# A change to a kernel

A Trainium2 kernel in raw Bass. Each change is traced through the code before it is run; then its result is given, and at the end why.

## The inputs

From the reference program:

~~~python
kernel_name = 'mk_adaln_d2_jaxref_r4_5ddfe7'
~~~

The reference program's inputs, by name, type and shape:

~~~text
L0_attn_x: float32 [16, 512, 256]
L0_attn_Wk: float32 [256, 256]
L0_attn_Wq: float32 [256, 256]
L0_attn_Wv: float32 [256, 256]
L0_attn_Wu: float32 [256, 256]
L0_attn_kln_w: float32 [16]
L0_attn_kln_b: float32 [16]
L0_attn_qln_w: float32 [16]
L0_attn_qln_b: float32 [16]
L0_ffn_w1_w: float32 [1024, 256]
L0_ffn_w1_s: float32 [1024]
L0_ffn_w2_w: float32 [1024, 256]
L0_ffn_w2_s: float32 [1024]
L0_ffn_h1_w: float32 [1024, 1024]
L0_ffn_h1_s: float32 [1024]
L0_ffn_h2_w: float32 [1024, 1024]
L0_ffn_h2_s: float32 [1024]
L0_ffn_w3_w: float32 [256, 1024]
L0_ffn_w3_s: float32 [256]
L0_c: float32 [16, 256]
L0_wmod: float32 [256, 1536]
L1_attn_W_in: float32 [256, 1024]
L1_attn_W_xproj: float32 [512, 96]
L1_attn_W_dt: float32 [64, 512]
L1_attn_b_dt: float32 [512]
L1_attn_A_log: float32 [512, 16]
L1_attn_D: float32 [512]
L1_attn_W_out: float32 [512, 256]
L1_ffn_weight: float32 [256, 256]
L1_ffn_bias: float32 [256]
L1_c: float32 [16, 256]
L1_wmod: float32 [256, 1536]
~~~

## The kernel

This version passes the check below. Parts that the changes do not touch are left out, as marked.

~~~python
from collections import namedtuple
from contextlib import ExitStack
import numpy as np
import concourse.bass as bass
from concourse import mybir
F32 = mybir.dt.float32
F32R = mybir.dt.float32r
I32 = mybir.dt.int32
ALU = mybir.AluOpType
ACT = mybir.ActivationFunctionType
AX = mybir.AxisListType
P = 128
D = 256
DC = D // P
T = 512
TT = T // P
HEADS = 16
HS = D // HEADS
HC = P // HS
HID = 1024
HM = HID // P
DI = 512
IM = DI // P
NS = 16
RANK = 64
FT = HM // 2 + 2 * HM + D // P
LN_EXP = "natural_log_exp_and_others"
BC2 = RANK + 2 * NS
QB = 32
BIG = 1.0e30
LN_EPS = 1e-5
QUADS = 4
# ... lines 33 to 36 left out
SA, CA, GA, SB, CB, GB = (DC * i for i in range(6))
Norm = namedtuple("Norm", "number outs")
Pass = namedtuple("Pass", "b att fin pre ffn nxt first before")
def build(nc, a, y_fm, x2_store=None):
    B = a["x_fm"].shape[0] - 1
    ctx = ExitStack()
    with ctx:
        def sb(name, shape, dt=F32):
            return ctx.enter_context(nc.sbuf_tensor(name, shape, dt))
        def sem(name):
            s = ctx.enter_context(nc.semaphore(name))
            sems.append(s)
            return s
        sems = []
        ident = sb("ident", [P, P])
        mean_mat = sb("mean_mat", [P, P])
        head_mat = sb("head_mat", [P, P])
        sum_sel = sb("sum_sel", [P, P])
        ident_r = sb("ident_r", [P, P], mybir.dt.bfloat16)
        causal_r = sb("causal_r", [P, P], mybir.dt.bfloat16)
        wqk = sb("wqk", [P, DC, 2 * D])
        wv = sb("wv", [P, DC, D])
        wu = sb("wu", [P, QUADS, D])
        win = sb("win", [P, DC, 2 * DI])
        wxp = sb("wxp", [P, IM, P])
        wdt = sb("wdt", [P, DI])
        wout = sb("wout", [P, IM, D])
        wdq = sb("wdq", [P, DC, D])
        bc_sel = sb("bc_sel", [P, 2 * NS], F32R)
        s1 = sb("s1", [P, HM])
        s2 = sb("s2", [P, HM])
        sh1 = sb("sh1", [P, HM])
        sh2 = sb("sh2", [P, HM])
        s3 = sb("s3", [P, DC])
        ffb = sb("ffb", [P, DC])
        bdt_neg = sb("bdt_neg", [P, IM])
        a_neg = sb("a_neg", [P, IM, NS])
        d_skip = sb("d_skip", [P, IM])
        qkw = sb("qkw", [P, 8])
        eps = sb("eps", [P, 1])
        mod = [sb("mod0", [P, 6 * DC, B + 1]), sb("mod1", [P, 6 * DC, B])]
# ... lines 78 to 83 left out
        xn = sb("xn", [P, DC, T])
        xa = sb("xa", [P, DC, T])
        xb = sb("xb", [P, DC, T])
# ... lines 87 to 96 left out
        ln_x = sb("ln_x", [P, DC, T])
# ... lines 98 to 104 left out
        b_rows = sb("b_rows", [P, 2, T])
        hb = sb("hb", [P, 8, T])
        def part(at, *dims):
            n = int(np.prod(dims))
            v = room[:, at - REST:at - REST + n] if at >= REST else kept[:, at:at + n]
            if len(dims) == 1:
                return v
            names = "abcd"[:len(dims)]
            kw = {names[i]: dims[i] for i in range(1, len(dims))}
            return v.rearrange(f"p ({' '.join(names)}) -> p {' '.join(names)}", **kw)
        REST = 7168
# ... lines 116 to 120 left out
        q_ver = part(REST + 2048, 2, DC, T)
        probs = [part(REST + 4096 + G_AT[i], 4, G_WIDTH[i]) for i in range(3)]
        v_pad = part(REST + 9216, TT, HEADS, 32)
        row_max = part(REST + 11264, 2, TT, P)
        o_sb = part(REST + 12288, QUADS, T)
        qk_sq = part(REST + 18432, 2, T)
        qk_rs = [xp[:, 2, :], xp[:, 3, :]] + [part(REST + 14336, 2, T)[:, i, :] for i in range(2)]
        next_log = qk_sq[:, 0, :]
        o_log = part(REST + 14336, T)
        PAIR = 2 * D // QB
        q_y, q_p, q_t1, q_t2, = (part(REST + 16384 + 512 * i, PAIR, QB) for i in range(4))
        z_s = part(REST + 16384, IM, T)
        xd_rows = part(REST + 18432, 2, PAIR, QB)
        x_dbl = part(REST + 15360, T)
        xd_t = part(REST + 18432, DC, T)
        h_parts = [v[:, 0:DC, :] for v in hid_b]
        gate = ln_x
        full = [ln_s[:, 0, :], ln_s[:, 1, :], h_ln[:, 0, :], h_ln[:, 1, :]]
        q_am = sb("q_am", [P, PAIR])
        q_sc = sb("q_sc", [P, PAIR])
        bc_parts = sb("bc_parts", [P, T], F32R)
# ... lines 142 to 148 stand in the diff
        mod_ready = sem("mod_ready")
        ln_mean, ln_cent, ln_sq, ln_var, ln_log, ln_rstd, ln_norm, ln_out = (
            sem(n) for n in ("ln_mean", "ln_cent", "ln_sq", "ln_var", "ln_log", "ln_rstd", "ln_norm", "ln_out"))
        f_mean, f_cent, f_sq, f_var, f_log, f_rstd, f_norm = (
            sem(n) for n in ("f_mean", "f_cent", "f_sq", "f_var", "f_log", "f_rstd", "f_norm"))
        next_mod, next_mean_done, next_cent, next_sq, next_var_done, next_ln, next_rstd_ready, next_norm = (
            sem(n) for n in ("next_mod", "next_mean_done", "next_cent", "next_sq", "next_var_done", "next_ln", "next_rstd_ready", "next_norm"))
        qk_done, v_done, qk_squared, qk_summed, qk_logged, qk_rstd_ready, v_copied, qk_normed = (
            sem(n) for n in ("qk_done", "v_done", "qk_squared", "qk_summed", "qk_logged", "qk_rstd_ready", "v_copied", "qk_normed"))
        pads_clear, ones_set, ver_even, ver_odd = (sem(n) for n in ("pads_clear", "ones_set", "ver_even", "ver_odd"))
        s_done, max_ready, max_turned, q_shifted, st_done, exp_done, p_masked, pv_done = (
            sem(n) for n in ("s_done", "max_ready", "max_turned", "q_shifted", "st_done", "exp_done", "p_masked", "pv_done"))
        o_copied, o_summed, o_logged, o_inverted, o_normed, att_out, att_added = (
            sem(n) for n in ("o_copied", "o_summed", "o_logged", "o_inverted", "o_normed", "att_out", "att_added"))
        w_loaded = [sem(f"w_loaded{i}") for i in range(3)]
        raw_loaded = [sem(f"raw_loaded{i}") for i in range(2)]
        hi_stored = [sem(f"hi_stored{i}") for i in range(3)]
        stage_loaded = [sem(f"stage_loaded{i}") for i in range(3)]
        w_rounded, w_split, w_measured, flag_turned = (sem(n) for n in ("w_rounded", "w_split", "w_measured", "flag_turned"))
        up_done, gate_ready, gated_up, up_rounded, mid_done, gelu_done, hid_split, ffn_added = (
            sem(n) for n in ("up_done", "gate_ready", "gated_up", "up_rounded", "mid_done", "gelu_done", "hid_split", "ffn_added"))
        h_rounded, h_split, att_in = (sem(n) for n in ("h_rounded", "h_split", "att_in"))
        xp_done, xp_copied, xd_done, xd_copied, xd_split, dt_done, dt_min, dt_exp, dt_log, dt_ready, u_ready, acc_init = (
            sem(n) for n in ("xp_done", "xp_copied", "xd_done", "xd_copied", "xd_split", "dt_done", "dt_min", "dt_exp", "dt_log",
                             "dt_ready", "u_ready", "acc_init"))
        b_spread, c_spread, a_ready, b_ready, scanned, y_ready, acc_done = (
            sem(n) for n in ("b_spread", "c_spread", "a_ready", "b_ready", "scanned", "y_ready", "acc_done"))
        tail_cols, tail_b, tail_c, tail_a, tail_u, tail_scanned, tail_y, tail_acc = (
            sem(n) for n in ("tail_cols", "tail_b", "tail_c", "tail_a", "tail_u", "tail_scanned", "tail_y", "tail_acc"))
        head_b, head_c, head_a, head_u, head_scanned, head_y, head_acc = (
            sem(n) for n in ("head_b", "head_c", "head_a", "head_u", "head_scanned", "head_y", "head_acc"))
        b_by_pool, b_copied = sem("b_by_pool"), sem("b_copied")
        tail_copied, tail_by_pool, head_copied, head_by_pool = (
            sem(n) for n in ("tail_copied", "tail_by_pool", "head_copied", "head_by_pool"))
        z_done, z_copied, z_ready, gated, out_done, out_added = (
            sem(n) for n in ("z_done", "z_copied", "z_ready", "gated", "out_done", "out_added"))
# ... lines 185 to 193 left out
        def bcast_c(v, n=DC):
            return v[:, None, :].to_broadcast([P, n, T])
# ... lines 196 to 215 left out
        def act_rstd(act, k, bk):
# ... lines 217 to 219 left out
            act.activation(bank(bk), ln_s[:, 0, :], ACT.Exp, scale=-0.5).then_inc(ln_rstd, 1)
        def act_affine(act, dst, k, m, scale, shift):
            act.wait_ge(ln_norm, k.number)
            for c in range(DC):
                act.activation(dst[:, c, :], ln_x[:, c, :], ACT.Identity, bias=m[:, shift + c:shift + c + 1],
                               scale=m[:, scale + c:scale + c + 1]).then_inc(ln_out, 1)
        QN = 13
        Q_POOL = (3, 12)
        def quant(eng, rows, G, own, n, i):
            y, p2, t1, t2 = (v[:, 0:G, :] for v in (q_y, q_p, q_t1, q_t2))
            if n + i > 0:
                eng.wait_ge(own, n + i)
            if i == 0:
                ins = eng.tensor_reduce(q_am[:, 0:G], rows, AX.X, ALU.max, apply_absolute_value=True)
            elif i == 1:
                ins = eng.tensor_scalar(q_sc[:, 0:G], q_am[:, 0:G], 1.0 / 7.5, 1e-30, ALU.mult, ALU.max)
            elif i == 2:
                ins = eng.reciprocal(q_am[:, 0:G], q_sc[:, 0:G])
            elif i == 3:
                ins = eng.tensor_tensor(y, rows, q_am[:, 0:G, None].to_broadcast([P, G, QB]), ALU.mult)
            elif i == 4:
                ins = eng.tensor_scalar(p2.bitcast(I32), y.bitcast(I32), 0x7F800000, None, ALU.bitwise_and)
            elif i == 5:
                ins = eng.tensor_scalar(p2, p2, 1.0, None, ALU.max)
            elif i == 6:
                ins = eng.scalar_tensor_tensor(t1, p2, 1.5 * 2.0 ** 20, y, ALU.mult, ALU.add)
            elif i == 7:
                ins = eng.scalar_tensor_tensor(t1, p2, -1.5 * 2.0 ** 20, t1, ALU.mult, ALU.add)
            elif i == 8:
                ins = eng.tensor_tensor(t2, t1, y, ALU.subtract)
            elif i == 9:
                ins = eng.scalar_tensor_tensor(t2, t2, 16.0, p2, ALU.mult, ALU.is_ge)
            elif i == 10:
                ins = eng.scalar_tensor_tensor(t2, t2, 0.125, p2, ALU.mult, ALU.mult)
            elif i == 11:
                ins = eng.tensor_tensor(t1, t1, t2, ALU.subtract)
# ... lines 256 to 370 stand in the diff
        QK_BANK = (6, 7, 6, 7)
        stage = part(0, 3, HM * P)
        def split_sync(sp):
            for t in range(FT + 1):
                if t < FT:
# ... lines 376 to 381 stand in the diff
                    sp.dma_start(w_hi[r], wring[:, r % 3, :].bitcast(F32)).then_inc(hi_stored[r % 3], 16)
            for i in range(3):
                sp.wait_ge(hi_stored[i], 16 * len(range(i, FT, 3)))
        def split_act(act, t):
            if t < FT:
# ... lines 387 to 390 left out
                act.activation(wring[:, t % 3, :], stage[:, t % 3, :], ACT.Copy).then_inc(w_rounded, 1)
        def split_dve(dve, t):
            if t < FT:
                dve.wait_ge(w_rounded, t + 1)
                dve.tensor_tensor(stage[:, t % 3, :], stage[:, t % 3, :], wring[:, t % 3, :].bitcast(F32), ALU.subtract).then_inc(w_split, 1)
                dve.wait_ge(w_split, t + 1)
                dve.tensor_reduce(rest_max[:, t:t + 1], stage[:, t % 3, :], AX.X, ALU.max,
# ... lines 398 to 401 left out
        def find_flag():
            with nc.Block() as block:
                @block.vector
                def _(dve):
                    dve.wait_ge(w_measured, FT)
                    dve.tensor_reduce(rest_col[:, :], rest_max[:, :], AX.X, ALU.max).then_inc(w_measured, 1)
                    dve.wait_ge(flag_turned, 1)
                    dve.tensor_reduce(rest_one[:, :], bank(0)[0:1, 0:P], AX.X, ALU.max).then_inc(w_measured, 1)
                    dve.wait_ge(w_measured, FT + 2)
                    dve.tensor_scalar(rest_flag[:, :], rest_one[:, :], 0.0, None, ALU.is_gt).then_inc(w_measured, 1)
                    dve.wait_ge(w_measured, FT + 3)
                @block.tensor
                def _(pe):
                    pe.wait_ge(w_measured, FT + 1)
                    pe.transpose(bank(0)[0:1, 0:P], rest_col[:, :], ident[:, :]).then_inc(flag_turned, 1)
# ... lines 417 to 502 left out
        def sync_pass(sp, p):
            b, att, fin, pre, ffn, nxt, first = p.b, p.att, p.fin, p.pre, p.ffn, p.nxt, p.first
            since, k_pre, k_fin, k_ffn = counting(p)
            if first:
# ... lines 507 to 512 stand in the diff
            if ffn:
                sp.wait_ge(att_added, since(att_added, DC))
                sp.wait_ge(rotated, since(rotated, 0))
                sp.dma_start(xn[:, :, :], a["x_fm"][b + 1]).then_inc(x_loaded, 16)
# ... lines 517 to 525 left out
        def finish(sp, p):
            since = counting(p)[0]
            if p.ffn:
                sp.wait_ge(x_loaded, since(x_loaded, 16))
            if p.fin:
                sp.wait_ge(stored, since(stored, 16))
        def gpsimd_pass(pool, p):
            b, att, fin, pre, ffn, nxt, first = p.b, p.att, p.fin, p.pre, p.ffn, p.nxt, p.first
            since, k_pre, k_fin, k_ffn = counting(p)
            def clear():
# ... lines 536 to 538 left out
                if att:
# ... lines 540 to 543 left out
                    pool.memset(v_pad[:, :, :, HS:HS + 1], 1.0).then_inc(ones_set, 1)
# ... lines 545 to 590 left out
            def split_hid(n):
                if ffn:
# ... lines 593 to 596 left out
                    to = hid_b if HM <= n < 2 * HM else hid_a
# ... lines 598 to 729 left out
        def tensor_pass(pe, p):
# ... lines 731 to 965 left out
            def fin_back(pair):
                if fin:
                    pe.wait_ge(quantised, since(quantised, QN * (pair + 1)))
                    rows = xd_rows[:, pair, :, :].rearrange("p a b -> p (a b)")
# ... lines 970 to 1118 left out
            scores_turned(2, 1)
            values(1, 1)
            head_spread(1, 0)
# ... lines 1122 to 1127 stand in the diff
            values(2, 0)
            turn_max(3)
            scores_turned(3, 0)
# ... lines 1131 to 1212 left out
            if ffn:
                with pe.If(has_rest > 0):
                    feed_forward(False)
                with pe.Else():
# ... lines 1217 to 1222 stand in the diff
            def split(*tiles):
                if first:
                    for t in tiles:
                        split_act(act, t)
            def next_affine():
                if nxt:
                    act.wait_ge(next_norm, since(next_norm, 1))
                    act.wait_ge(next_mod, since(next_mod, 1))
                    for c in range(DC):
                        act.activation(ln_x[:, c, :], ln_x[:, c, :], ACT.Identity, bias=m_next[:, SA + c:SA + c + 1],
                                       scale=m_next[:, CA + c:CA + c + 1]).then_inc(att_in, 1)
            def tail_decay(j, *ms):
                if fin:
                    for m in ms:
# ... lines 1237 to 1241 left out
                        act.activation(hb[:, 4 + m, m % 2:T], dt[:, m, m % 2:T], ACT.Identity, bias=1.0,
                                       scale=a_neg[:, m, n:n + 1]).then_inc(tail_a, 1)
            def head_decay(j, *ms):
                if pre:
                    for m in ms:
# ... lines 1247 to 1252 left out
                        act.activation(hb[:, 4 + m, m % 2:T], dt[:, m, m % 2:T], ACT.Identity, bias=1.0,
                                       scale=a_neg[:, m, j:j + 1]).then_inc(head_a, 1)
            def decay(n, h):
                if pre:
                    for m in (2 * h, 2 * h + 1):
# ... lines 1258 to 1263 left out
                        act.activation(bank(2 + m % 2), dt[:, m, :], ACT.Identity, bias=1.0,
                                       scale=a_neg[:, m, n:n + 1]).then_inc(a_ready, 1)
# ... lines 1266 to 1295 left out
            def ffn_affine(c, to, signal):
                if ffn:
# ... lines 1298 to 1301 left out
                    act.activation(to[:, c, :], ln_x[:, c, :], ACT.Identity, bias=m0[:, SB + c:SB + c + 1],
                                   scale=m0[:, CB + c:CB + c + 1]).then_inc(signal, 1)
# ... lines 1304 to 1378 left out
            def even_version(i):
                if att:
# ... lines 1381 to 1383 left out
                    act.activation((q_ver, k_ver)[i % 2][:, 0, i // 2, :], qk_rs[i], ACT.Identity, bias=qkw[:, w + 1:w + 2],
                                   scale=qkw[:, w:w + 1]).then_inc(ver_even, 1)
            def odd_version(i):
                if att:
# ... lines 1388 to 1390 left out
                    act.activation((q_ver, k_ver)[i % 2][:, 1, i // 2, :], qk_rs[i], ACT.Identity, bias=qkw[:, w + 1:w + 2],
                                   scale=qkw[:, w:w + 1]).then_inc(ver_odd, 1)
# ... lines 1393 to 1466 left out
            def skip(m):
                if pre:
# ... lines 1469 to 1471 left out
                    act.activation(acc[:, m, :], xp[:, m, :], ACT.Identity, scale=d_skip[:, m:m + 1]).then_inc(acc_init, 1)
# ... lines 1473 to 1479 left out
            def fin_affine():
                if fin:
                    act.wait_ge(mod_ready, since(mod_ready, 2 * att + pre + 2 * fin))
                    act_affine(act, h_ln, k_fin, m2, CB, SB)
            def fin_rows(pair):
                if fin:
# ... lines 1486 to 1489 left out
                    act.activation(xd_rows[:, pair, :, :].rearrange("p a b -> p (a b)"), bank((FA, FB)[pair]), ACT.Copy).then_inc(tok_copied, 1)
            def fin_cols():
                if fin:
                    act.wait_ge(back_done, since(back_done, 2))
                    for pair in range(2):
                        act.activation(xd_t[:, :, pair * BACK_N:(pair + 1) * BACK_N], bank((FA, FB)[pair]).rearrange("p (c t) -> p c t", c=DC),
                                       ACT.Copy).then_inc(back_copied, 1)
            def fin_bias(m):
                if fin:
                    act.wait_ge(ff_added, since(ff_added, m + 1))
                    act.wait_ge(mod_ready, since(mod_ready, 2 * att + pre + 2 * fin))
                    act.activation(xc[:, m, :], xc[:, m, :], ACT.Identity, bias=gbias[:, m:m + 1]).then_inc(out_ready, 1)
            def store_y():
# ... lines 1503 to 1508 stand in the diff
            copy_tail(0)
            head_rstd(1)
            even_version(0)
            even_version(1)
            square(2)
# ... lines 1514 to 1538 stand in the diff
            copy_xp(0)
# ... lines 1540 to 1546 stand in the diff
            copy_xp(3)
            copy_tail(3)
            exp_probs(1, 0)
            copy_xd()
# ... lines 1551 to 1567 stand in the diff
            head_decay(0, 2, 3)
# ... lines 1569 to 1575 stand in the diff
            fin_rstd()
            exp_probs(2, 1)
            copy_out(1)
# ... lines 1579 to 1581 left out
            exp_probs(2, 2)
            head_decay(1, 0, 1)
            head_decay(1, 2, 3)
# ... lines 1585 to 1590 stand in the diff
            invert_sums(2)
            copy_out(3)
            invert_sums(3)
# ... lines 1594 to 1670 left out
            decay(11, 0)
            next_square()
            next_rstd()
# ... lines 1674 to 1679 stand in the diff
            def split(*tiles):
                if first:
                    for t in tiles:
                        split_dve(dve, t)
            def pick_mod():
# ... lines 1685 to 1690 left out
                for on, dst, layer, at in picks:
                    if on:
                        src = mod[layer][:, :, at:at + 1] if isinstance(at, int) else mod[layer][:, :, bass.ds(at, 1)]
# ... lines 1694 to 1696 left out
                if att:
                    dve.tensor_tensor(g3[:, :], m0[:, GB:GB + DC], s3[:, :], ALU.mult).then_inc(mod_ready, 1)
                    n += 1
                if fin:
                    dve.tensor_tensor(gbias[:, :], m2[:, GB:GB + DC], ffb[:, :], ALU.mult).then_inc(mod_ready, 1)
                    n += 1
                dve.wait_ge(mod_ready, since(mod_ready, n))
            def pick_next():
                if nxt:
                    dve.wait_ge(att_in, since(att_in, 0))
# ... lines 1707 to 1864 left out
            def split_bc():
                if pre:
                    dve.wait_ge(xd_copied, since(xd_copied, 2))
                    dve.tensor_tensor(bc_parts[BC2:P, :], bank(FB)[BC2:P, :], bc_parts[BC2:P, :].bitcast(F32), ALU.subtract).then_inc(xd_split, 1)
# ... lines 1869 to 1872 left out
            def out_add(m):
                if fin:
                    dve.wait_ge(out_done, since(out_done, m + 1))
                    dve.wait_ge(rotated, since(rotated, 0))
                    dve.scalar_tensor_tensor(xc[:, m, :], bank((FA, FB)[m]), m2[:, GA + m:GA + m + 1], xc[:, m, :], ALU.mult,
# ... lines 1878 to 1884 left out
            def quant_at(pair, *steps):
                if fin:
                    for i in steps:
                        if i == 0:
                            dve.wait_ge(tok_copied, since(tok_copied, pair + 1))
                        quant(dve, xd_rows[:, pair, :, :], PAIR, quantised, since(quantised, QN * pair), i)
            def ff_add(m):
                if fin:
# ... lines 1893 to 1962 stand in the diff
            head_out(0, 1)
            find_max(3, 2)
            weigh(1)
            quant_at(0, 0, 1, 2)
            shift_q(3)
            quant_at(0, 4, 5, 6, 7, 8, 9, 10, 11)
# ... lines 1969 to 1974 stand in the diff
            att_add(1)
            head_scan(1, 0)
# ... lines 1977 to 2058 left out
        def run(passes):
            with nc.Block() as block:
                @block.sync
                def _(sp):
                    for p in passes:
                        sync_pass(sp, p)
                    for p in passes:
                        finish(sp, p)
                @block.gpsimd
                def _(pool):
                    for p in passes:
                        gpsimd_pass(pool, p)
                @block.tensor
                def _(pe):
                    for p in passes:
                        tensor_pass(pe, p)
                @block.scalar
                def _(act):
                    for p in passes:
                        scalar_pass(act, p)
                @block.vector
                def _(dve):
                    for p in passes:
                        vector_pass(dve, p)
        def turn_over():
            with nc.Block() as block:
                @block.gpsimd
                def _(pool):
                    pool.sem_clear(range(sems[0].num, sems[-1].num + 1))
        def closing():
# ... lines 2089 to 2102 left out
            Ln = namedtuple("Ln", "src dst x sq mean_at var_at at scale shift")
# ... lines 2104 to 2115 left out
            with nc.Block() as block:
                @block.gpsimd
                def _(pool):
# ... lines 2119 to 2493 left out
                def _(dve):
# ... lines 2495 to 2500 left out
                    def scale(i):
# ... lines 2502 to 2569 left out
                    def quantise(i, pair, *steps):
                        k = outs[i]
                        rows = k.rows[:, pair, :].rearrange("p (a b) -> p a b", b=QB)
# ... lines 2573 to 2629 left out
                    scale(1)
# ... lines 2631 to 2635 left out
                    quantise(0, 0, *range(9, QN))
                    quantise(0, 1, *range(6))
                    scale(2)
                    quantise(0, 1, *range(6, QN))
                    quantise(1, 0, *range(QN))
                    quantise(1, 1, *range(QN))
                    ff_add(0, 0)
                    ff_add(0, 1)
                    ff_add(1, 0)
                    ff_add(1, 1)
# ... lines 2646 to 2666 stand in the diff
        feed = Pass(0, False, False, False, True, True, False, ())
        whole_0 = Pass(0, True, False, False, True, True, False, ())
        run([feed, Pass(1, True, False, True, True, True, False, (whole_0,))])
        turn_over()
        with nc.Fori(0, (B - 2) // 7) as turn:
            steady = []
            for i in range(7):
                steady.append(Pass(turn * 7 + (2 + i), True, True, True, True, True, False, tuple(steady)))
            run(steady)
            turn_over()
        closing()
def rows_in(w, chunks):
    return np.ascontiguousarray(w.reshape(chunks, P, -1).transpose(1, 0, 2))
def columns(v):
    return np.ascontiguousarray(v.reshape(-1, P).T)
def kernel(**inputs):
    import concourse.bacc as _bacc
    from concourse.bass_utils import run_bass_kernel_spmd as _run
    g = {k: np.asarray(v) for k, v in inputs.items()}
    x = g["L0_attn_x"]
    B = x.shape[0]
    f = np.float32
    a = {}
    x_fm = x.reshape(B, T, DC, P).transpose(0, 3, 2, 1)
# ... lines 2691 to 2693 left out
    wu = np.zeros((2, 2, 4, 32, D), f)
# ... lines 2695 to 2705 left out
    a["qk_ln"] = np.stack([np.tile(g[f"L0_attn_{n}"], P // HS) for n in ("qln_w", "qln_b", "kln_w", "kln_b")], axis=1)
    a["win"] = rows_in(g["L1_attn_W_in"], DC)
    wxp = g["L1_attn_W_xproj"]
# ... lines 2709 to 2716 left out
    part, col = np.arange(P)[:, None], np.arange(P)[None, :]
# ... lines 2718 to 2735 left out
~~~

## The check

Each version is built for the chip and then run in the instruction-level simulator with its race detector on. The run must end, and the outputs must be finite and agree with the reference within bounds. A version can fail by a data race, a semaphore race, a deadlock, NaN or inf, wrong values, a read of memory that it has not written, or a refusal by the build. The simulator fills memory that was never written with NaN and refuses most reads of bytes that still belong to an earlier tile. The race detector takes semaphore waits and drains, with what follows from them, as order. Queue order serves between TensorE's matmuls and transposes, except in the row-tile case below; on another engine it does not order a compute instruction's write after an earlier compute instruction's read, whatever the distance. It also counts as data races, when nothing orders them, two engines on one PSUM bank and 32-partition quadrant, reads included; two matmuls from different row tiles of one tiling mode into one bank and quadrant; and two Pool instructions in which different Q7 cores both read or both write the same 16 partitions, the cores being counted from each operand's start partition. A wait on an engine's compute instruction covers its earlier compute instructions. Most reads of SBUF or PSUM bytes last written under another tensor's name are refused, padding included.

## Change 1, to the kernel above

~~~diff
--- before.py
+++ after.py
@@ -142,7 +142,7 @@
         ps = ctx.enter_context(nc.psum_tensor("ps", [P, 8, 512], F32))
         def bank(i):
             return ps[:, i, :]
-        loaded = sem("loaded")
+        loaded, c_loaded, mod_loaded = sem("loaded"), sem("c_loaded"), sem("mod_loaded")
         set_pe, set_act, set_dve, set_pool = (sem(f"set_{e}") for e in ("pe", "act", "dve", "pool"))
         x_loaded = sem("x_loaded")
         stored = sem("stored")
@@ -256,115 +256,168 @@
             else:
                 ins = eng.tensor_tensor(rows, t1, q_sc[:, 0:G, None].to_broadcast([P, G, QB]), ALU.mult)
             ins.then_inc(own, 1)
-        c_t = part(REST + 0, DC, B)
-        c_s = part(REST + 64, 2, DC * B)
-        wm = [part(REST + 2560 + i * DC * 6 * D, DC, 6 * D) for i in range(2)]
         c_in = part(REST + 128, 2, DC * B)
-        a_log = part(REST + 256, IM * NS)
+        c_s = part(6144, 2, DC * B)
+        wm = [part(REST + 2560, DC, 6 * D), part(3072, DC, 6 * D)]
+        tmp_g = part(6208, 2 * 2 * DC * B)
         qk_in = part(REST + 384, 4)
         pair_cols = part(REST + 388, 4)
         causal_in = part(REST + 2080, P)
         grp = part(REST + 400, DC * 2 * D // HS)
-        ffw = part(REST + 1024, DC * D // QB, QB)
-        tmp_g = part(REST + 1536, 2 * 2 * DC * B)
         sel_in = part(REST + 2048, 2 * NS)
-        SETUP_LOADS = [(ident, "ident"), (mean_mat, "mean_mat"), (head_mat, "head_mat"), (sum_sel, "sum_sel"), (wqk, "wqk"), (wv, "wv"), (wu, "wu"),
-                       (win, "win"), (wxp, "wxp"), (wdt, "wdt"), (wout, "wout"), (s1, "s1"), (s2, "s2"), (sh1, "sh1"),
-                       (sh2, "sh2"), (s3, "s3"), (ffb, "ffb"), (bdt_neg, "bdt"), (d_skip, "d_skip")]
+        ffw = b_rows.rearrange("p a b -> p (a b)")[:, 0:DC * D].rearrange("p (a b) -> p a b", b=QB)
+        LATER = [(wxp, "wxp"), (wdt, "wdt"), (win, "win"), (s1, "s1"), (s2, "s2"), (sh1, "sh1"), (sh2, "sh2"),
+                 (ffb, "ffb"), (bdt_neg, "bdt"), (d_skip, "d_skip"), (wout, "wout")]
+        N_LATER = len(LATER) + 3
         def whole(t):
             return t[tuple(slice(None) for _ in t.shape)]
-        with nc.Block() as block:
-            n_set = len(SETUP_LOADS) + 10
-            @block.sync
-            def _(sp):
-                sp.dma_start(c_in[:, 0, :], a["c0"]).then_inc(loaded, 16)
-                sp.dma_start(c_in[:, 1, :], a["c1"]).then_inc(loaded, 16)
-                sp.dma_start(wm[0], a["wmod0"]).then_inc(loaded, 16)
-                sp.dma_start(wm[1], a["wmod1"]).then_inc(loaded, 16)
-                sp.dma_start(a_log, a["a_log"]).then_inc(loaded, 16)
-                sp.dma_start(sel_in, a["bc_sel"]).then_inc(loaded, 16)
-                sp.dma_start(qk_in, a["qk_ln"]).then_inc(loaded, 16)
-                sp.dma_start(pair_cols, a["pair_cols"]).then_inc(loaded, 16)
-                sp.dma_start(causal_in, a["causal"]).then_inc(loaded, 16)
-                sp.dma_start(ffw.rearrange("p a b -> p (a b)"), a["ffw"]).then_inc(loaded, 16)
-                for t, name in SETUP_LOADS:
-                    sp.dma_start(whole(t), a[name]).then_inc(loaded, 16)
-                sp.dma_start(xn[:, :, :], a["x_fm"][0]).then_inc(x_loaded, 16)
-                sp.wait_ge(x_loaded, 16)
-            @block.scalar
-            def _(act):
-                act.wait_ge(loaded, 16 * n_set)
-                act.activation(c_s, c_in, ACT.Silu).then_inc(set_act, 1)
-                act.activation(a_neg[:, :, :].rearrange("p a b -> p (a b)"), a_log, ACT.Exp).then_inc(set_act, 1)
-                for i in range(2):
-                    act.wait_ge(set_pe, 1 + i)
-                    act.activation(mod[i][:, :, 0:B], ps[:, i, 0:6 * DC * B].rearrange("p (a b) -> p a b", b=B), ACT.Copy).then_inc(set_act, 1)
-                act.wait_ge(set_pe, 3)
-                act.activation(wdq[:, :, :], ps[:, 2:2 + DC, 0:D], ACT.Copy).then_inc(set_act, 1)
-                act.activation(bc_sel[:, :], sel_in, ACT.Copy).then_inc(set_act, 1)
-                act.activation(ident_r[:, :], ident[:, :], ACT.Copy).then_inc(set_act, 1)
-                act.activation(causal_r[:, :], causal_in, ACT.Copy).then_inc(set_act, 1)
-            @block.tensor
-            def _(pe):
-                pe.wait_ge(loaded, 16 * n_set)
-                pe.wait_ge(set_act, 1)
-                for i in range(2):
+        def a_rows():
+            return a_neg[:, :, :].rearrange("p a b -> p (a b)")
+        LATER_LOADS = [(wm[1], "wmod1"), (a_rows(), "a_log"), (ffw.rearrange("p a b -> p (a b)"), "ffw")] + [(whole(t), name) for t, name in LATER]
+        def modulation(pe, i, m, bk):
+            for c in range(DC):
+                mm = pe.matmul(bank(bk)[:, m * B:(m + 1) * B], wm[i][:, c, m * P:(m + 1) * P],
+                               c_s[:, i, c * B:(c + 1) * B], start=(c == 0), stop=(c == DC - 1))
+            return mm
+        def copy_modulation(act, i, bk):
+            act.activation(mod[i][:, :, 0:B], bank(bk)[:, 0:6 * DC * B].rearrange("p (a b) -> p a b", b=B), ACT.Copy).then_inc(set_act, 1)
+        def scales_of(dve, i):
+            for at in (CA, CB):
+                v = mod[i][:, at:at + DC, 0:B]
+                dve.tensor_scalar(v, v, 1.0, None, ALU.add).then_inc(set_dve, 1)
+        def gates_of(dve, i, n):
+            for j, at in enumerate((GA, GB)):
+                v = mod[i][:, at:at + DC, 0:B]
+                t = tmp_g[:, j * DC * B:(j + 1) * DC * B].rearrange("p (a b) -> p a b", b=B)
+                dve.tensor_scalar(t, v, 0.0, 2.0, ALU.is_ge, ALU.mult).then_inc(set_dve, 1)
+                dve.scalar_tensor_tensor(v, v, -1.0, v, ALU.mult, ALU.max).then_inc(set_dve, 1)
+                n += 2
+                dve.wait_ge(set_dve, n)
+                dve.tensor_scalar(v, v, 0.25, None, ALU.max).then_inc(set_dve, 1)
+                n += 1
+                dve.wait_ge(set_dve, n)
+                dve.scalar_tensor_tensor(v, t, -1.0, v, ALU.add, ALU.mult).then_inc(set_dve, 1)
+                n += 1
+        def opening():
+            n_opening = 11
+            with nc.Block() as block:
+                @block.sync
+                def _(sp):
+                    sp.dma_start(c_in[:, 0, :], a["c0"]).then_inc(c_loaded, 16)
+                    sp.dma_start(c_in[:, 1, :], a["c1"]).then_inc(c_loaded, 16)
+                    sp.dma_start(whole(mean_mat), a["mean_mat"]).then_inc(x_loaded, 16)
+                    sp.dma_start(xn[:, :, :], a["x_fm"][0]).then_inc(x_loaded, 16)
+                    sp.dma_start(wm[0], a["wmod0"]).then_inc(mod_loaded, 16)
+                    sp.dma_start(qk_in, a["qk_ln"]).then_inc(loaded, 16)
+                    sp.dma_start(pair_cols, a["pair_cols"]).then_inc(loaded, 16)
+                    sp.dma_start(sel_in, a["bc_sel"]).then_inc(loaded, 16)
+                    sp.dma_start(causal_in, a["causal"]).then_inc(loaded, 16)
+                    for t, name in [(ident, "ident"), (wqk, "wqk"), (head_mat, "head_mat"), (sum_sel, "sum_sel"), (s3, "s3"), (wv, "wv"), (wu, "wu")]:
+                        sp.dma_start(whole(t), a[name]).then_inc(loaded, 16)
+                    sp.wait_ge(loaded, 16 * n_opening)
+                    sp.wait_ge(x_loaded, 32)
+                    sp.wait_ge(mod_loaded, 16)
+                    sp.wait_ge(c_loaded, 32)
+                @block.scalar
+                def _(act):
+                    act.wait_ge(c_loaded, 32)
+                    act.activation(c_s, c_in, ACT.Silu).then_inc(set_act, 1)
+                    act.preload_act_table_set(LN_EXP)
+                    act.wait_ge(next_cent, 1)
+                    act.activation(qk_sq, ln_x[:, :, :], ACT.Square).then_inc(next_sq, 1)
+                    act.wait_ge(next_var_done, 1)
+                    act.wait_ge(set_pool, 1)
+                    act.activation(next_log, bank(7), ACT.Ln, bias=eps[:, 0:1]).then_inc(next_ln, 1)
+                    act.wait_ge(next_ln, 1)
+                    act.activation(bank(7), next_log, ACT.Exp, scale=-0.5).then_inc(next_rstd_ready, 1)
+                    act.wait_ge(set_pe, 1)
+                    copy_modulation(act, 0, 0)
+                    act.wait_ge(next_norm, 1)
+                    act.wait_ge(set_dve, 2)
+                    for c in range(DC):
+                        act.activation(ln_x[:, c, :], ln_x[:, c, :], ACT.Identity, bias=mod[0][:, SA + c, 0:1],
+                                       scale=mod[0][:, CA + c, 0:1]).then_inc(att_in, 1)
+                    act.wait_ge(loaded, 16 * n_opening)
+                    act.activation(bc_sel[:, :], sel_in, ACT.Copy).then_inc(set_act, 1)
+                    act.activation(ident_r[:, :], ident[:, :], ACT.Copy).then_inc(set_act, 1)
+                    act.activation(causal_r[:, :], causal_in, ACT.Copy).then_inc(set_act, 1)
+                @block.tensor
+                def _(pe):
+                    pe.wait_ge(x_loaded, 32)
+                    for c in range(DC):
+                        mm = pe.matmul(bank(6), mean_mat[:, :], xn[:, c, :], start=(c == 0), stop=(c == DC - 1))
+                    mm.then_inc(next_mean_done, 1)
+                    pe.wait_ge(mod_loaded, 16)
+                    pe.wait_ge(set_act, 1)
                     for m in range(6 * DC):
-                        for c in range(DC):
-                            mm = pe.matmul(ps[:, i, m * B:(m + 1) * B], wm[i][:, c, m * P:(m + 1) * P],
-                                           c_s[:, i, c * B:(c + 1) * B], start=(c == 0), stop=(c == DC - 1))
+                        mm = modulation(pe, 0, m, 0)
+                        if m == 3:
+                            pe.wait_ge(next_sq, 1)
+                            for c in range(DC):
+                                vv = pe.matmul(bank(7), mean_mat[:, :], qk_sq[:, c, :], start=(c == 0), stop=(c == DC - 1))
+                            vv.then_inc(next_var_done, 1)
                     mm.then_inc(set_pe, 1)
-                pe.wait_ge(set_dve, QN)
-                for r in range(DC):
-                    rows = ffw.rearrange("p a b -> p (a b)")
-                    for c in range(DC):
-                        mm = pe.transpose(ps[:, 2 + c, r * P:(r + 1) * P], rows[:, r * D + c * P:r * D + (c + 1) * P], ident[:, :])
-                mm.then_inc(set_pe, 1)
-            @block.gpsimd
-            def _(pool):
-                pool.memset(eps[:, :], LN_EPS).then_inc(set_pool, 1)
-            @block.vector
-            def _(dve):
-                dve.wait_ge(loaded, 16 * n_set)
-                for i in range(QN):
-                    quant(dve, ffw, DC * D // QB, set_dve, 0, i)
-                w_h = wqk[:, :, :].rearrange("p c (h s) -> p (c h) s", s=HS)
-                G = DC * 2 * D // HS
-                dve.tensor_reduce(grp, w_h, AX.X, ALU.add).then_inc(set_dve, 1)
-                dve.wait_ge(set_dve, QN + 1)
-                dve.tensor_scalar(grp, grp, 1.0 / HS, None, ALU.mult).then_inc(set_dve, 1)
-                dve.wait_ge(set_dve, QN + 2)
-                dve.tensor_tensor(w_h, w_h, grp[:, :, None].to_broadcast([P, G, HS]), ALU.subtract).then_inc(set_dve, 1)
-                for p in range(2):
-                    dve.tensor_scalar(qkw[:, 4 * p:4 * p + 2], qk_in[:, 0:2], pair_cols[:, p:p + 1], 1.0 / float(np.sqrt(HS)),
-                                      ALU.mult, ALU.mult).then_inc(set_dve, 1)
-                    dve.tensor_scalar(qkw[:, 4 * p + 2:4 * p + 4], qk_in[:, 2:4], pair_cols[:, p:p + 1], None, ALU.mult).then_inc(set_dve, 1)
-                dve.wait_ge(set_dve, QN + 7)
-                for p in range(2):
-                    dve.tensor_tensor(qkw[:, 4 * p + 3:4 * p + 4], qkw[:, 4 * p + 3:4 * p + 4], pair_cols[:, 2 + p:3 + p], ALU.add).then_inc(set_dve, 1)
-                dve.wait_ge(set_act, 2)
-                dve.tensor_scalar(a_neg[:, :, :], a_neg[:, :, :], -1.0, None, ALU.mult).then_inc(set_dve, 1)
-                dve.tensor_scalar(bdt_neg[:, :], bdt_neg[:, :], -1.0, None, ALU.mult).then_inc(set_dve, 1)
-                n = QN + 11
-                for i in range(2):
-                    dve.wait_ge(set_act, 3 + i)
-                    for at in (CA, CB):
-                        v = mod[i][:, at:at + DC, 0:B]
-                        dve.tensor_scalar(v, v, 1.0, None, ALU.add).then_inc(set_dve, 1)
-                        n += 1
-                    for j, at in enumerate((GA, GB)):
-                        v = mod[i][:, at:at + DC, 0:B]
-                        t = tmp_g[:, j * DC * B:(j + 1) * DC * B].rearrange("p (a b) -> p a b", b=B)
-                        dve.tensor_scalar(t, v, 0.0, 2.0, ALU.is_ge, ALU.mult).then_inc(set_dve, 1)
-                        dve.scalar_tensor_tensor(v, v, -1.0, v, ALU.mult, ALU.max).then_inc(set_dve, 1)
-                        n += 2
-                        dve.wait_ge(set_dve, n)
-                        dve.tensor_scalar(v, v, 0.25, None, ALU.max).then_inc(set_dve, 1)
-                        n += 1
-                        dve.wait_ge(set_dve, n)
-                        dve.scalar_tensor_tensor(v, t, -1.0, v, ALU.add, ALU.mult).then_inc(set_dve, 1)
-                        n += 1
-                        dve.wait_ge(set_dve, n)
+                @block.gpsimd
+                def _(pool):
+                    pool.memset(eps[:, :], LN_EPS).then_inc(set_pool, 1)
+                    pool.memset(xb[:, :, :], 0.0).then_inc(set_pool, 1)
+                    pool.memset(mod[0][:, :, B:B + 1], 0.0).then_inc(set_pool, 1)
+                    pool.wait_ge(set_pool, 3)
+                @block.vector
+                def _(dve):
+                    dve.wait_ge(next_mean_done, 1)
+                    dve.tensor_tensor(ln_x[:, :, :], xn[:, :, :], bcast_c(bank(6)), ALU.subtract).then_inc(next_cent, 1)
+                    dve.wait_ge(next_rstd_ready, 1)
+                    dve.tensor_tensor(ln_x[:, :, :], ln_x[:, :, :], bcast_c(bank(7)), ALU.mult).then_inc(next_norm, 1)
+                    dve.wait_ge(set_act, 2)
+                    scales_of(dve, 0)
+                    gates_of(dve, 0, 2)
+                    dve.wait_ge(loaded, 16 * n_opening)
+                    n = 10
+                    w_h = wqk[:, :, :].rearrange("p c (h s) -> p (c h) s", s=HS)
+                    G = DC * 2 * D // HS
+                    dve.tensor_reduce(grp, w_h, AX.X, ALU.add).then_inc(set_dve, 1)
+                    dve.wait_ge(set_dve, n + 1)
+                    dve.tensor_scalar(grp, grp, 1.0 / HS, None, ALU.mult).then_inc(set_dve, 1)
+                    dve.wait_ge(set_dve, n + 2)
+                    dve.tensor_tensor(w_h, w_h, grp[:, :, None].to_broadcast([P, G, HS]), ALU.subtract).then_inc(set_dve, 1)
+                    for p in range(2):
+                        dve.tensor_scalar(qkw[:, 4 * p:4 * p + 2], qk_in[:, 0:2], pair_cols[:, p:p + 1], 1.0 / float(np.sqrt(HS)),
+                                          ALU.mult, ALU.mult).then_inc(set_dve, 1)
+                        dve.tensor_scalar(qkw[:, 4 * p + 2:4 * p + 4], qk_in[:, 2:4], pair_cols[:, p:p + 1], None, ALU.mult).then_inc(set_dve, 1)
+                    dve.wait_ge(set_dve, n + 7)
+                    for p in range(2):
+                        dve.tensor_tensor(qkw[:, 4 * p + 3:4 * p + 4], qkw[:, 4 * p + 3:4 * p + 4], pair_cols[:, 2 + p:3 + p], ALU.add).then_inc(set_dve, 1)
+                    dve.wait_ge(set_dve, n + 9)
+        def later_pe(pe):
+            pe.wait_ge(loaded, 16 * N_LATER)
+            for m in range(6 * DC):
+                mm = modulation(pe, 1, m, 5)
+            mm.then_inc(set_pe, 1)
+        def later_act(act):
+            act.wait_ge(loaded, 16 * N_LATER)
+            act.activation(a_rows(), a_rows(), ACT.Exp).then_inc(set_act, 1)
+            act.wait_ge(set_pe, 1)
+            copy_modulation(act, 1, 5)
+        def later_dve(dve):
+            dve.wait_ge(set_act, 2)
+            scales_of(dve, 1)
+            gates_of(dve, 1, 2)
+            dve.tensor_scalar(a_neg[:, :, :], a_neg[:, :, :], -1.0, None, ALU.mult).then_inc(set_dve, 1)
+            dve.tensor_scalar(bdt_neg[:, :], bdt_neg[:, :], -1.0, None, ALU.mult).then_inc(set_dve, 1)
+        def feed_dve(dve):
+            for i in range(QN):
+                quant(dve, ffw, DC * D // QB, set_dve, 12, i)
+        def feed_pe(pe):
+            pe.wait_ge(set_dve, 12 + QN)
+            rows = ffw.rearrange("p a b -> p (a b)")
+            for r in range(DC):
+                for c in range(DC):
+                    mm = pe.transpose(bank(2)[:, c * D + r * P:c * D + (r + 1) * P], rows[:, r * D + c * P:r * D + (c + 1) * P], ident[:, :])
+            mm.then_inc(set_pe, 1)
+        def feed_act(act):
+            act.wait_ge(set_pe, 2)
+            act.activation(wdq[:, :, :], bank(2).rearrange("p (c n) -> p c n", c=DC), ACT.Copy).then_inc(set_act, 1)
         TAIL, HEAD, POOL_B = 4, 2, 1
         SPREAD, FA, FB = 5, 7, 6
         BACK_N = 2 * P
@@ -376,6 +429,9 @@
                     if t >= 3:
                         sp.wait_ge(w_measured, t - 2)
                     sp.dma_start(stage[:, t % 3, :], a["wffn"][t]).then_inc(stage_loaded[t % 3], 16)
+                    if 3 <= t < 3 + N_LATER:
+                        to, name = LATER_LOADS[t - 3]
+                        sp.dma_start(to, a[name]).then_inc(loaded, 16)
                 if t >= 1:
                     r = t - 1
                     sp.wait_ge(w_rounded, r + 1)
@@ -507,6 +563,7 @@
                 split_sync(sp)
                 sp.wait_ge(w_split, FT)
                 first_tiles(sp)
+                sp.wait_ge(loaded, 16 * N_LATER)
             elif att:
                 sp.wait_ge(mid_done, since(mid_done, 0))
                 first_tiles(sp)
@@ -1122,6 +1179,8 @@
             values(1, 2)
             scores(3, 2)
             row_sums(1)
+            if first:
+                later_pe(pe)
             head_spread(0, 1)
             fin_turn(0)
             scores_turned(2, 2)
@@ -1217,6 +1276,8 @@
                     feed_forward(True)
             else:
                 feed_forward(True)
+            if ffn and not att:
+                feed_pe(pe)
         def scalar_pass(act, p):
             b, att, fin, pre, ffn, nxt, first = p.b, p.att, p.fin, p.pre, p.ffn, p.nxt, p.first
             since, k_pre, k_fin, k_ffn = counting(p)
@@ -1503,6 +1564,7 @@
                 if fin:
                     act.wait_ge(out_ready, since(out_ready, DC))
                     act.dma_start(y_fm[b - 2], xc[:, :, :]).then_inc(stored, 16)
+            split(0, 1)
             square(0)
             square(1)
             head_rstd(0)
@@ -1514,25 +1576,25 @@
             head_rstd(2)
             tail_decay(0, 0, 1, 2, 3)
             odd_version(0)
-            split(0)
+            split(2)
             square(3)
             odd_version(1)
             odd_version(2)
-            split(1)
+            split(3)
             even_version(2)
             head_rstd(3)
             even_version(3)
-            split(2, 3)
+            split(4, 5)
             copy_v(0)
-            split(4, 5, 6)
+            split(6, 7, 8)
             tail_decay(1, 0, 1, 2, 3)
             copy_tail(1)
             copy_v(1)
-            split(7, 8, 9)
+            split(9, 10, 11)
             pre_square()
             pre_rstd()
             exp_probs(0, 0)
-            split(10)
+            split(12)
             odd_version(3)
             pre_affine()
             tail_decay(2, 0, 1, 2, 3)
@@ -1540,7 +1602,7 @@
             copy_xp(1)
             copy_tail(2)
             exp_probs(0, 1)
-            split(11)
+            split(13)
             tail_decay(3, 0, 1)
             exp_probs(0, 2)
             copy_xp(2)
@@ -1551,17 +1613,17 @@
             copy_bc()
             tail_decay(3, 2, 3)
             copy_out(0)
-            split(12, 13, 14)
+            split(14, 15, 16)
             dt_bias(0)
             exp_probs(1, 1)
-            split(15, 16)
+            split(17, 18)
             dt_bias(1)
             invert_sums(0)
-            split(17)
+            split(19)
             dt_bias(2)
             dt_bias(3)
             exp_probs(1, 2)
-            split(18, 19, 20)
+            split(20, 21)
             softplus()
             copy_head(0)
             head_decay(0, 0, 1)
@@ -1569,7 +1631,6 @@
             skip(0)
             skip(1)
             exp_probs(2, 0)
-            split(21)
             skip(2)
             skip(3)
             fin_square()
@@ -1585,6 +1646,8 @@
             exp_probs(3, 0)
             copy_head(1)
             copy_out(2)
+            if first:
+                later_act(act)
             exp_probs(3, 1)
             fin_rows(1)
             exp_probs(3, 2)
@@ -1674,6 +1737,8 @@
             next_affine()
             decay(11, 1)
             rotate_b()
+            if ffn and not att:
+                feed_act(act)
         def vector_pass(dve, p):
             b, att, fin, pre, ffn, nxt, first = p.b, p.att, p.fin, p.pre, p.ffn, p.nxt, p.first
             since, k_pre, k_fin, k_ffn = counting(p)
@@ -1893,70 +1958,72 @@
                     dve.wait_ge(ff_done, since(ff_done, m + 1))
                     dve.scalar_tensor_tensor(xc[:, m, :], bank((FA, FB)[m]), m2[:, GB + m:GB + m + 1], xc[:, m, :], ALU.mult,
                                              ALU.add).then_inc(ff_added, 1)
+            split(0, 1)
+            if ffn and not att:
+                feed_dve(dve)
             normalise(0)
             normalise(1)
             tail_in(0, 0)
             find_max(0, 0)
             pick_mod()
             normalise(2)
-            split(0)
+            split(2)
             tail_scan(0, 0)
             tail_scan(0, 1)
             find_max(0, 1)
-            split(1)
+            split(3)
             normalise(3)
-            split(2)
+            split(4)
             tail_out(0, 0)
             tail_out(0, 1)
             find_max(0, 2)
-            split(3)
+            split(5)
             pre_centre()
             shift_q(0)
             tail_in(1, 0)
             find_max(1, 0)
-            split(4, 5, 6)
+            split(6, 7, 8)
             tail_scan(1, 0)
             pre_scale()
             tail_out(1, 0)
             tail_scan(1, 1)
             tail_out(1, 1)
             find_max(1, 1)
-            split(7, 8)
+            split(9, 10)
             tail_in(2, 0)
             tail_scan(2, 0)
             tail_out(2, 0)
             find_max(1, 2)
-            split(9, 10)
+            split(11, 12)
             tail_scan(2, 1)
             shift_q(1)
-            split(11)
+            split(13)
             tail_out(2, 1)
             find_max(2, 0)
-            split(12, 13)
+            split(14, 15)
             tail_in(3, 0)
             tail_scan(3, 0)
             tail_out(3, 0)
             find_max(2, 1)
-            split(14)
+            split(16)
             split_bc()
             tail_scan(3, 1)
             tail_out(3, 1)
             find_max(2, 2)
-            split(15)
+            split(17)
             weigh(0)
-            split(16)
+            split(18)
             shift_q(2)
-            split(17)
+            split(19)
             clip_dt()
             find_max(3, 0)
-            split(18, 19, 20)
+            split(20, 21)
             out_add(0)
             head_in(0, 0)
             out_add(1)
             head_scan(0, 0)
             fin_centre()
             find_max(3, 1)
-            split(21)
             head_scan(0, 1)
             fin_scale()
             head_out(0, 0)
@@ -1969,6 +2036,8 @@
             head_in(1, 0)
             quant_at(1, 0, 1, 2)
             weigh(2)
+            if first:
+                later_dve(dve)
             quant_at(1, 4, 5, 6, 7, 8, 9, 10, 11)
             weigh(3)
             att_add(0)
@@ -2646,21 +2715,8 @@
                 @block.sync
                 def _(sp):
                     sp.wait_ge(stored, 32)
-        with nc.Block() as block:
-            @block.gpsimd
-            def _(pool):
-                pool.memset(xb[:, :, :], 0.0).then_inc(set_pool, 1)
-                pool.wait_ge(set_pool, 2)
-        with nc.Block() as block:
-            @block.gpsimd
-            def _(pool):
-                pool.memset(mod[0][:, :, B:B + 1], 0.0).then_inc(set_pool, 1)
-                pool.wait_ge(set_pool, 3)
-            @block.scalar
-            def _(act):
-                act.preload_act_table_set(LN_EXP)
         has_rest = None
-        run([Pass(-1, False, False, False, False, True, False, ())])
+        opening()
         turn_over()
         run([Pass(0, True, False, False, False, False, True, ())])
         has_rest = find_flag()
~~~

### Trace

1. Hunks in order.
- Sems: `c_loaded`, `mod_loaded` join `loaded`.
- Setup: `c_s` moves to kept 6144, `tmp_g` to kept 6208, `wm[1]` to kept 3072, `ffw` to `b_rows`; `a_log` now lands in `a_neg`. `opening()` replaces the setup block and the `Pass(-1)` run. The rest becomes `later_*` (bank 5) and `feed_*` (bank 2).
- `split_sync` adds 14 loads on `loaded`; `sync_pass` waits for them.
- PE gets `later_pe` and `feed_pe`; ACT and DVE get their counterparts.
- The `split` calls on ACT and DVE move earlier.
- The end drops two blocks and calls `opening()`.

2. Are the load counts right? The opening issues `qk_in`, `pair_cols`, `sel_in`, `causal_in` and seven listed tensors on `loaded`, so 11, which matches `n_opening = 11`. `x_loaded` gets two loads (32), `c_loaded` two (32) and `mod_loaded` one (16). `turn_over` then clears them. Later, `LATER` has 11 names plus 3, so `N_LATER` is 14. `if 3 <= t < 3 + N_LATER` covers t = 3..16, indices 0..13, below FT = 4 + 16 + 2 = 22. All full-sum waits.

3. Do the moved buffers overlap? `stage` is kept 0..3072. `wm[1]` holds 2·1536 = 3072 words, 3072..6144. `c_s` starts at 6144 with 4B words; the old layout gave it 64 words before `c_in` at REST+128, so B is at most 16 and it ends by 6208, where `tmp_g` starts. `tmp_g` takes at most 128 words, below 7168. In room, `wm[0]` is REST+2560..5632, clear of `causal_in` (2080..2208), `grp` (400..464) and `qk_sq` (from 18432). `ffw` takes 512 of `b_rows`' 1024 words. The kept parts in lines 116 to 120 are left out. `first_tiles` waits `w_split`, which covers the subtract's reads of `wring` but not the later reduce of `stage`; this suggests a destination in `wring`, not kept.

4. The opening's layer norm. PE writes bank 6 after `x_loaded` 32. DVE subtracts into `ln_x`, `next_cent`. ACT squares into `qk_sq`, `next_sq`. PE writes bank 7 between groups m = 3 and m = 4 of bank 0; group 3 is closed, and a start flag in bank 7 clears no bits of bank 0. ACT waits `next_var_done` and `set_pool` 1 (`eps`), writes `next_log` over `qk_sq[:, 0]`, whose PE readers are covered by `next_var_done`, waits `next_ln`, then writes bank 7. DVE multiplies after `next_rstd_ready`, which also covers the Square's read of `ln_x`. No two engines share a bank without a wait.

5. Modulation in the opening. PE waits `mod_loaded` and `set_act` 1, and raises `set_pe` 1 after m = 11. ACT copies bank 0 to `mod[0][:, :, 0:B]`, `set_act` 2. DVE runs `scales_of`, `set_dve` 2. ACT waits `set_dve` 2 and `next_norm`, then reads SA and CA columns; `gates_of` only writes GA and GB. Pool's memset touches column B only. No overlap.

6. `gates_of` lost its last wait. With n = 2: two ops give 4, wait 4, one op gives 5, wait 5, one op gives 6. For j = 1 the values are 8, 9, 10. GB and its own half of `t` do not depend on j = 0's last write. In the opening n = 10 follows: three ops on `grp` and `wqk` to 13, four `qkw` to 17 = n + 7, two to 19 = n + 9. In the first pass the end is 10 + `a_neg` + `bdt_neg` = 12, the base that `feed_dve` uses.

7. Do counts survive from the first run to feed? No `turn_over` stands between `find_flag()` and `run([feed, ...])`. `set_act`: Exp 1, copy 2; `set_pe`: 1 in `later_pe`, 2 in `feed_pe`, and `feed_act` waits 2. `feed_pe` waits 12 + 13 = 25, the end of `quant`. Each wait has one set of increments.

8. Could `later_pe` deadlock? It needs load t = 16, hence `w_measured` 14, hence DVE `split(13)`, placed after `shift_q(1)`, and ACT `split(13)`, placed before `exp_probs(0, 2)`. PE has already passed `values(1, 2)`, which uses the group that ACT's `exp_probs(1, 2)` feeds, beyond `split(19)`. So the loads are under way. `later_act` waits only `loaded` and PE's bank 5. DVE's `weigh(2)` before `later_dve` presumably depends on `invert_sums(2)`, which ACT reaches after `later_act` without waiting for `later_dve`. No cycle shows.

9. Do the moved splits cycle? ACT `split(6, 7, 8)` reaches load 8, which needs `w_measured` 6, that is DVE `split(5)` after `find_max(0, 2)`. The old `split(4, 5, 6)` reached load 6, needing 4, that is old `split(3)` at the same spot. ACT `split(5)` needs DVE `split(2)`, behind `find_max(0, 0)` and `normalise(2)`; versions 0 and 1 and `head_rstd(2)` come earlier on ACT. From there both lists are shifted by two: old 7, 8, 9 are 9, 10, 11, old 11 is 13, old 17 is 19. The dependencies keep their depth. Each of 0..21 occurs once in each list.

10. Bank 5 in the first pass: `SPREAD = 5` belongs to the interleaved `head_spread` and its kin, gated by pre or fin, both false. Attention banks other than those of `QK_BANK` are unprinted, but that interleaving needs 5 free of them.

11. Bank 2 in feed. `decay` writes `bank(2 + m % 2)` up to `decay(11, 1)`, beside the feed-forward of the same pass, so banks 2 and 3 look free of it. The transposes put c·256 + r·128, 0..511, in one bank, fp32. `feed_act` reads it last on ACT, and no printed PE wait names it. In Pass 1 PE's qk work goes to banks 6 and 7; scores need `ver_even` and `ver_odd`, ACT instructions after `feed_act`, which cover it. The bank of the V matmuls is left out.

12. Scratch of `feed_dve`: `q_y` to `q_t2` are REST+16384..18432, 16 groups of 32 each; `next_log` is at 18432. `z_s` shares them only under pre or fin, later. `Exp` in place on `a_neg` is elementwise, and `LN_EXP` is preloaded after `Silu`.

13. What did `Pass(-1)` leave that `opening` does not? `xb`, column B and `ln_x` are provided; the next-modulation tile is read directly from `mod[0]`. The lines of `clear()` ahead of `if att:` and those of the rotation are left out, but the first pass runs `clear()` too. The later weights are read only by pre, fin or ffn, after the block ends.

14. No certain fault appears. The riskiest new access is `feed_act`'s read of bank 2 against Pass 1, closed for scores by the version waits. Next is `later_pe`'s read of `c_s`, closed by `part(6144, ...)` above `wm[1]`. The forecast is a pass, with a data race as the main alternative.

Verdict before the run: it passes the check (chance of passing: 75 in 100).

### Result

The version passed the check. It also gave the right result on a Trainium2 chip.

## Why change 1 passed

A near version failed with a data race:

~~~text
RaceCondition: Single-core race (core 0)
READ(q_am) without proper synchronization with prior op WRITE(q_am) which is DVE instruction #113, but this READ is only synchronized with DVE instructions through #112.
Prior Instruction I-4630 : DVE TensorReduce out=[dt.float32@q_am_set:[[16, 128], [1, 16]]] in=[dt.float32@b_rows_set:[[1024, 128], [32, 16], [1, 32]]] op=AluOpType.max axis=AxisListType.X apply_absolute_value=True  update:S[set_dve]++1
[cut]
~~~

From that version to this one:

~~~diff
--- before.py
+++ after.py
@@ -408,7 +408,7 @@
         def feed_dve(dve):
             for i in range(QN):
-                quant(dve, ffw, DC * D // QB, set_dve, 0, i)
+                quant(dve, ffw, DC * D // QB, set_dve, 12, i)
         def feed_pe(pe):
-            pe.wait_ge(set_dve, QN)
+            pe.wait_ge(set_dve, 12 + QN)
             rows = ffw.rearrange("p a b -> p (a b)")
             for r in range(DC):
@@ -417,5 +417,5 @@
             mm.then_inc(set_pe, 1)
         def feed_act(act):
-            act.wait_ge(set_pe, 1)
+            act.wait_ge(set_pe, 2)
             act.activation(wdq[:, :, :], bank(2).rearrange("p (c n) -> p c n", c=DC), ACT.Copy).then_inc(set_act, 1)
         TAIL, HEAD, POOL_B = 4, 2, 1
~~~

The place most easily broken is the starting count of `set_dve` in the feed pass. No `turn_over()` stands between `run([Pass(0, True, False, False, False, False, True, ())])` and `run([feed, ...])`, so `feed_dve` starts with what `later_dve` left: 2 from `scales_of`, 8 from `gates_of`, then `a_neg` and `bdt_neg`, 12 in all. The line that keeps it right is `quant(dve, ffw, DC * D // QB, set_dve, 12, i)`. Step 0 waits for 12, step 1 for 13, so step 1 cannot start before step 0's increment.

The near version passed 0. Step 1 then waited for 1, which old increments had already met. Its message names the `TensorReduce` writing `q_am` from `b_rows_set`, DVE instruction #113, and a read synchronised only through #112. The reader is cut; it is likely step 1's `tensor_scalar`.

The message shows, and the Trainium skill's VectorE page says, that program order does not make a same-engine read after write safe; for the race detector a wait that covers the write, or an explicit drain, must come between. `pe.wait_ge(set_dve, 12 + QN)` and `act.wait_ge(set_pe, 2)` correct the same stale base, since `later_pe` leaves 1 on `set_pe`; no message shows those two failing. The near version on a chip: not run.

The trace in hindsight. Step 7, with step 6's total, decided it: no clear before feed, 12 as base, 25 for `feed_pe`, 2 for `feed_act`. The last sentence of step 13 is false as written: `later_pe`, `later_act` and `later_dve` read `wm[1]`, `a_neg` and `bdt_neg` inside the first pass, where pre, fin and ffn are all false. No fault follows, because the `loaded` waits in `later_pe` and `later_act`, and `dve.wait_ge(set_act, 2)` after them, cover those loads.

Step 8 is incomplete: before load t = 16 the sync loop at t = 15 also waits `w_rounded` 15, hence ACT's `split(14, 15, 16)`. That still precedes `exp_probs(1, 2)`, so no cycle follows.

Step 14 ranked the bank 2 read and `c_s` highest; the near failure lay in the counts of step 7.

Steps 3 (`first_tiles`), 8 (`weigh(2)`), 10, 11, 12 (`z_s`) and 13 rested on left-out lines or a guess. The simulator pass settles their races and deadlocks on the paths that ran with these inputs, and the chip run gave the right result; neither prints the missing lines.

To carry over. When setup work moves into a later pass that reuses a semaphore, find the last clear before it and add up every increment since; each wait threshold, same-engine ones included, must start from that sum.
